# A change to a kernel

A Trainium2 kernel in Tile for eight cores. Each change is traced through the code before it is run; then its result is given, and at the end why.

## The inputs

From the reference program:

~~~python
kernel_name = 'mk_conv_preact_d2_conv_nchw256_c097e9'
~~~

The reference program's inputs, by name, type and shape, before any split over the cores:

~~~text
x: bfloat16 [4, 256, 64, 64]
L0_conv_cfc: bfloat16 [256, 2]
L0_conv_theta_w: bfloat16 [128, 256]
L0_conv_theta_b: bfloat16 [128]
L0_conv_phi_w: bfloat16 [128, 256]
L0_conv_phi_b: bfloat16 [128]
L0_conv_g_w: bfloat16 [128, 256]
L0_conv_g_b: bfloat16 [128]
L0_conv_out_w: bfloat16 [256, 128]
L0_conv_out_b: bfloat16 [256]
L1_conv_w_qkv: bfloat16 [768, 256]
L1_conv_w_out: bfloat16 [256, 256]
L1_conv_b_out: bfloat16 [256]
L1_conv_g: bfloat16 [256]
~~~

## The kernel

This version passes the check below.

~~~python
from concourse import mybir, masks
A = mybir.AluOpType
AF = mybir.ActivationFunctionType
AX = mybir.AxisListType
BF = mybir.dt.bfloat16
F32 = mybir.dt.float32
G8 = [list(range(8))]
NS = 4
EPS = 1e-5
ATT_SCALE = 32 ** -0.5 / 4096.0
def input_shard_spec():
    return {"x": (None, None, ("core_a", "core_b", "hbm"), None)}
class K:
    def __init__(self, tc, ins, outs, pool, wp, st, acc, wk):
        self.tc, self.nc, self.ins = tc, tc.nc, ins
        self.pool, self.wp = pool, wp
        self.stp, self.accp, self.wkp = st, acc, wk
        self.x = ins["x"].rearrange("n (t p) h w -> p n t (h w)", p=128)
        self.out = outs[0].rearrange("n (t p) h w -> p n t (h w)", p=128)
    def const(self, shape, dt, name):
        return self.pool.tile(shape, dt, name=name)
    ONE = {"qs", "ek", "v", "ekt", "eq", "qn", "qt", "cw", "allm", "lv", "rs", "at", "sq", "xn", "nq", "neg", "m8", "m1", "mb"}
    def tmp(self, shape, dt, name):
        return self.wp.tile(shape, dt, name=name, bufs=1 if name in self.ONE else 2)
    def ps(self, shape=(128, 512), dt=F32):
        return self.wkp.tile(list(shape), dt, name="wk")
    def gather(self, out, src, pat, stream):
        with self.tc.collective(
            replica_groups=G8, shared_outs=[out], sems=1, stream=stream
        ) as cc:
            (r,) = cc.sems
            inc = cc.remote_dma_broadcast_einops(out, src, remote_sem=r, repeat=pat)
            cc.wait_inc(r, inc, acquire=[out])
    def load(self):
        nc, ins = self.nc, self.ins
        self.xs = self.const([128, NS, 2, 512], BF, "xs")
        nc.sync.dma_start(out=self.xs[:, 0], in_=self.x[:, 0])
        self.w3 = self.const([128, 3, 256], BF, "w3")
        for k, nm in enumerate(("theta", "phi", "g")):
            nc.scalar.dma_start(out=self.w3[:, k, :], in_=ins[f"L0_conv_{nm}_w"][:, :])
        self.vb = self.const([128, 16], BF, "vb")
        vb = self.vb
        nc.vector.memset(vb[:], 0.0)
        def col(eng, k, nm, n):
            src = ins[nm]
            if n == 1:
                eng.dma_start(out=vb[:, k : k + 1], in_=src.rearrange("(p o) -> p o", o=1))
            else:
                eng.dma_start(out=vb[:, k : k + 2], in_=src.rearrange("(t p) -> p t", p=128))
        self.nc.scalar.dma_start(
            out=vb[:, 9:13].rearrange("p (t k) -> p t k", t=2),
            in_=ins["L0_conv_cfc"].rearrange("(t p) k -> p t k", p=128),
        )
        col(nc.scalar, 0, "L0_conv_theta_b", 1)
        col(nc.scalar, 1, "L0_conv_phi_b", 1)
        col(nc.gpsimd, 2, "L0_conv_g_b", 1)
        col(nc.gpsimd, 3, "L0_conv_out_b", 2)
        col(nc.gpsimd, 5, "L1_conv_b_out", 2)
        col(nc.gpsimd, 7, "L1_conv_g", 2)
    def load_rest(self):
        nc, ins = self.nc, self.ins
        for n in range(1, NS):
            nc.sync.dma_start(out=self.xs[:, n], in_=self.x[:, n])
        self.ow = self.const([128, 2, 128], BF, "ow")
        nc.sync.dma_start(out=self.ow[:], in_=ins["L0_conv_out_w"].rearrange("(k p) e -> p k e", p=128))
        self.wq = self.const([128, 6, 256], BF, "wq")
        nc.sync.dma_start(out=self.wq[:], in_=ins["L1_conv_w_qkv"].rearrange("(k p) c -> p k c", p=128))
        self.wo = self.const([128, 2, 256], BF, "wo")
        nc.sync.dma_start(out=self.wo[:], in_=ins["L1_conv_w_out"].rearrange("(k p) e -> p k e", p=128))
    def consts(self):
        nc = self.nc
        nc.scalar.preload_act_table_set("natural_log_exp_and_others")
        self.ident = self.const([128, 128], BF, "ident")
        masks.make_identity(nc, self.ident[:])
        self.bd = self.const([128, 128], F32, "bd")
        bd3 = self.bd[:].rearrange("p (g e) -> p g e", e=8)
        nc.gpsimd.memset(self.bd[:], 0.125)
        nc.gpsimd.affine_select(
            out=bd3, in_=bd3, compare_op=A.is_ge, fill=0.0, base=0,
            pattern=[[-8, 16], [0, 8]], channel_multiplier=1,
        )
        nc.gpsimd.affine_select(
            out=bd3, in_=bd3, compare_op=A.is_ge, fill=0.0, base=7,
            pattern=[[8, 16], [0, 8]], channel_multiplier=-1,
        )
        self.cst = self.const([128, 2], F32, "cst")
        nc.vector.memset(self.cst[:, 0:1], EPS)
        self.ones = self.const([128, 128], BF, "ones")
        nc.vector.memset(self.ones[:], 1.0)
        self.dmin = self.const([128, 1], F32, "dmin")
        nc.vector.memset(self.dmin[:], 1.0)
        self.fall = [self.const([128, 8], F32, f"fall{n}") for n in range(NS)]
        self.shift = [self.const([128, 1], F32, f"shift{n}") for n in range(NS)]
        self.avg = self.const([128, 128], BF, "avg")
        nc.vector.memset(self.avg[:], 1.0 / 256)
        self.avgf = self.const([128, 128], F32, "avgf")
        nc.vector.memset(self.avgf[:], 1.0 / 256)
        self.bdctx = [self.const([128, 2, 128], BF, f"bdctx{i}") for i in range(2)]
        for b in self.bdctx:
            nc.gpsimd.memset(b[:], 0.0)
        self.mine = [self.const([128, 4, 257], BF, f"mine{n}") for n in range(NS)]
        for n in range(NS):
            nc.gpsimd.memset(self.mine[n][:, :, 256:257], 1.0)
    def weights0(self):
        nc = self.nc
        self.vf = self.const([128, 16], F32, "vf")
        nc.vector.tensor_copy(self.vf[:], self.vb[:])
        self.w3t = self.const([128, 2, 384], BF, "w3t")
        for t in range(2):
            p = self.ps((128, 384), BF)
            for k in range(3):
                nc.tensor.transpose(p[:, k * 128 : k * 128 + 128], self.w3[:, k, t * 128 : t * 128 + 128], self.ident[:])
            nc.scalar.copy(self.w3t[:, t, :], p[:])
    def weights1(self):
        nc = self.nc
        self.owt = self.const([128, 256], BF, "owt")
        p = self.ps((128, 256), BF)
        for k in range(2):
            nc.tensor.transpose(p[:, k * 128 : k * 128 + 128], self.ow[:, k, :], self.ident[:])
        nc.scalar.copy(self.owt[:], p[:])
        p = self.ps((128, 4))
        for k in range(2):
            nc.tensor.matmul(p[:, k : k + 1], self.owt[:, k * 128 : k * 128 + 128], self.vb[:, 2:3], start=True, stop=True)
        self.ob = self.const([128, 2], F32, "ob")
        nc.vector.tensor_tensor(self.ob[:], p[:, 0:2], self.vf[:, 3:5], A.add)
    def weights2(self):
        nc = self.nc
        self.qvt = self.const([128, 2, 512], BF, "qvt")
        self.kt = self.const([128, 2, 256], BF, "kt")
        for t in range(2):
            p = self.ps((128, 768), BF)
            for j, k in enumerate((0, 1, 4, 5, 2, 3)):
                nc.tensor.transpose(p[:, j * 128 : j * 128 + 128], self.wq[:, k, t * 128 : t * 128 + 128], self.ident[:])
            nc.scalar.copy(self.qvt[:, t, :], p[:, 0:512])
            nc.scalar.copy(self.kt[:, t, :], p[:, 512:768])
        self.wot = self.const([128, 2, 256], BF, "wot")
        mw = self.const([128, 2], F32, "mw")
        for t in range(2):
            p = self.ps((128, 256), BF)
            for k in range(2):
                nc.tensor.transpose(p[:, k * 128 : k * 128 + 128], self.wo[:, k, t * 128 : t * 128 + 128], self.ident[:])
            nc.vector.tensor_reduce(mw[:, t : t + 1], p[:], AX.X, A.add)
            nc.vector.tensor_scalar(mw[:, t : t + 1], mw[:, t : t + 1], 1.0 / 256, 0.0, A.mult, A.add)
            nc.vector.tensor_scalar(self.wot[:, t, :], p[:], mw[:, t : t + 1], 0.0, A.subtract, A.add)
        p = self.ps((128, 4))
        nc.tensor.matmul(p[:, 0:2], self.avgf[:], self.vf[:, 5:7], start=True, stop=True)
        bs = self.const([128, 2], F32, "bs")
        nc.vector.tensor_copy(bs[:], p[:, 0:2])
        bm = self.const([128, 1], F32, "bm")
        nc.vector.tensor_tensor(bm[:], bs[:, 0:1], bs[:, 1:2], A.add)
        self.bc = self.const([128, 2], F32, "bc")
        nc.vector.tensor_scalar(self.bc[:], self.vf[:, 5:7], bm[:, 0:1], 0.0, A.subtract, A.add)
    def partial_stats(self, src, name, T):
        nc = self.nc
        s = self.tmp([128, T, 6], F32, name)
        for t in range(T):
            nc.vector.bn_stats(s[:, t, :], src[t])
        return s
    def gather_stats(self, s, name, T):
        g = self.tmp([128, T, 8, 6], F32, name)
        self.gather(g[:], s[:], "R p t f -> S p t R f", "st")
        return g
    def gate(self, g, name, T):
        nc = self.nc
        tt = nc.vector.tensor_tensor
        stt = nc.vector.scalar_tensor_tensor
        mv = self.tmp([128, T, 2], F32, name + "mv")
        for t in range(T):
            nc.vector.bn_aggr(mv[:, t, :], g[:, t].rearrange("p r f -> p (r f)"))
        ex = self.tmp([128, 2, T], F32, name + "ex")
        tt(ex[:, 1], mv[:, :, 0], mv[:, :, 0], A.mult)
        nc.vector.tensor_copy(ex[:, 0], mv[:, :, 0])
        tt(ex[:, 1], ex[:, 1], mv[:, :, 1], A.add)
        p = self.ps((128, 2, T))
        nc.tensor.matmul(p[:].rearrange("p k t -> p (k t)"), self.bd[:], ex[:].rearrange("p k t -> p (k t)"), start=True, stop=True)
        c = self.tmp([128, 8, T], F32, name + "c")
        vk, g2, d, wc, a, b, a1, b1 = (c[:, i, :] for i in range(8))
        uw = self.tmp([128, 2, T], F32, name + "uw")
        nc.vector.tensor_scalar(vk, mv[:, :, 1], 4096.0 / 4095.0, 0.0, A.mult, A.add)
        gm = self.tmp([128, 2, T], F32, name + "gm")
        nc.vector.tensor_copy(gm[:], p[:])
        tt(g2, gm[:, 0], gm[:, 0], A.mult)
        stt(uw[:, 0], gm[:, 1], EPS, g2, A.add, A.subtract)
        stt(uw[:, 1], uw[:, 0], EPS, vk, A.mult, A.add)
        rr = self.tmp([128, 2, T], F32, name + "rr")
        nc.scalar.activation(rr[:], uw[:], AF.Ln)
        nc.scalar.activation(rr[:], rr[:], AF.Exp, scale=-0.5)
        S = T // 2
        cf = self.vf[:, 9:13].rearrange("p (t k) -> p t k", t=2)
        tt(d, mv[:, :, 0], gm[:, 0], A.subtract)
        for s in range(S):
            sl = slice(2 * s, 2 * s + 2)
            tt(d[:, sl], d[:, sl], cf[:, :, 0], A.mult)
            tt(wc[:, sl], uw[:, 1, sl], cf[:, :, 1], A.mult)
        tt(wc, wc, rr[:, 1], A.mult)
        tt(wc, wc, d, A.add)
        tt(wc, wc, rr[:, 0], A.mult)
        nc.vector.tensor_scalar(wc, wc, -80.0, -1.0, A.max, A.mult)
        nc.scalar.activation(wc, wc, AF.Exp)
        stt(b, gm[:, 0], -1.0, rr[:, 0], A.mult, A.mult)
        nc.vector.tensor_scalar(wc, wc, 1.0, 0.0, A.add, A.add)
        nc.vector.reciprocal(wc, wc)
        tt(a, rr[:, 0], wc, A.mult)
        tt(b, b, wc, A.mult)
        return a, b, a1, b1
    def residual(self, n, co, o):
        nc = self.nc
        a, b, a1, b1 = co
        sl = slice(o, o + 2)
        nc.vector.tensor_scalar(a1[:, sl], a[:, sl], 1.0, 0.0, A.add, A.add)
        nc.vector.tensor_tensor(b1[:, sl], b[:, sl], self.ob[:], A.add)
        for t in range(2):
            nc.vector.tensor_scalar(self.xr[n][:, t, :], self.xs[:, n, t, :], a1[:, o + t : o + t + 1], b1[:, o + t : o + t + 1], A.mult, A.add)
    def norm_max(self, src, dst):
        nc = self.nc
        q = self.tmp([128, 512], BF, "nq")
        view = q[:] if len(src.shape) == 2 else q[:].rearrange("p (k e) -> p k e", e=128)
        nc.vector.tensor_tensor(view, src, src, A.mult)
        p = self.ps()
        nc.tensor.matmul(p[:], self.ones[:], q[:], start=True, stop=True)
        nc.vector.tensor_reduce(dst, p[:], AX.X, A.max)
    def project(self, n, co, o):
        nc = self.nc
        a, b = co[:2]
        s = self.tmp([128, 2, 512], BF, "s")
        for t in range(2):
            nc.vector.tensor_scalar(s[:, t, :], self.xs[:, n, t, :], a[:, o + t : o + t + 1], b[:, o + t : o + t + 1], A.mult, A.add)
        yield 1
        m = self.mine[n]
        p = self.ps()
        for t in range(2):
            nc.tensor.matmul(p[:], self.w3t[:, t, 128:256], s[:, t, :], start=t == 0, stop=t == 1)
        nc.scalar.activation(m[:, :, 0:128], p[:].rearrange("p (k e) -> p k e", e=128), AF.Identity, bias=self.vf[:, 1:2])
        nrm = self.tmp([128, 2], F32, "nrm")
        yield 1
        self.norm_max(m[:, :, 0:128], nrm[:, 0:1])
        p = self.ps()
        for k in range(4):
            for t in range(2):
                nc.tensor.matmul(p[:, k * 128 : k * 128 + 128], s[:, t, k * 128 : k * 128 + 128], self.w3t[:, t, 256:384], start=t == 0, stop=t == 1)
        nc.vector.tensor_copy(m[:, :, 128:256], p[:].rearrange("p (k e) -> p k e", e=128))
        yield 1
        p = self.ps()
        for t in range(2):
            nc.tensor.matmul(p[:], self.w3t[:, t, 0:128], s[:, t, :], start=t == 0, stop=t == 1)
        nc.scalar.activation(self.th[n][:], p[:], AF.Identity, bias=self.vf[:, 0:1])
        ev = self.ev[n]
        srcs = [m[:, k, :] for k in range(4)]
        dsts = [e[:] for e in ev]
        pats = ["R p f -> S p R f"] * 4
        srcs.insert(1, nrm[:, 0:1])
        dsts.insert(1, self.fall[n][:])
        pats.insert(1, "R p f -> S p (R f)")
        with self.tc.collective(replica_groups=G8, shared_outs=dsts, sems=5, stream="kv") as cc:
            incs = [
                cc.remote_dma_broadcast_einops(dsts[k], srcs[k], remote_sem=cc.sems[k], repeat=pats[k])
                for k in range(5)
            ]
            for k in range(5):
                cc.wait_inc(cc.sems[k], incs[k], acquire=[dsts[k]])
        yield 1
        self.norm_max(self.th[n][:], nrm[:, 1:2])
        yield 2
        sh = self.shift[n]
        nc.vector.tensor_reduce(nrm[:, 0:1], self.fall[n][:], AX.X, A.max)
        nc.vector.tensor_tensor(sh[:], nrm[:, 0:1], nrm[:, 1:2], A.add)
        nc.vector.tensor_scalar(sh[:], sh[:], -0.505, 60.0, A.mult, A.add)
        nc.vector.tensor_scalar(sh[:], sh[:], 0.0, 0.0, A.min, A.add)
        self.residual(n, co, o)
        yield 1
    LA = 2
    def row_max(self, n, half):
        nc = self.nc
        neg = self.tmp([1, 256], BF, "neg")
        for i in range(2):
            b = half * 256 + i * 128
            m8 = self.tmp([128, 8], F32, "m8")
            for q in range(8):
                p = self.ps((128, 4, 128))
                nc.tensor.matmul(
                    p[:], self.th[n][:, b : b + 128], self.ev[n][q // 2][:, 4 * (q % 2) : 4 * (q % 2) + 4, 0:128],
                    start=True, stop=True,
                )
                nc.vector.tensor_reduce(m8[:, q : q + 1], p[:], AX.XY, A.max)
            m = self.tmp([128, 1], F32, "m1")
            nc.vector.tensor_reduce(m[:], m8[:], AX.X, A.max)
            mb = self.tmp([128, 1], BF, "mb")
            nc.vector.tensor_scalar(mb[:], m[:], -1.0, 0.0, A.mult, A.add)
            p = self.ps((1, 128), BF)
            nc.tensor.transpose(p[:], mb[:], self.ident[:])
            nc.vector.tensor_copy(neg[:, i * 128 : i * 128 + 128], p[:])
        return neg
    def attention(self, n, safe=False):
        nc = self.nc
        th, ev = self.th[n], self.ev[n]
        js = [(k, 2 * r) for k in range(4) for r in range(4)]
        for half in range(2):
            acc = self.accp.tile([128, 2, 129], F32, name="acc")
            self.acc[n, half] = acc
            pes = {}
            if safe:
                neg = self.row_max(n, half)
            def qk(j):
                k, r = js[j]
                sp = self.stp.tile([128, 2, 256], F32, name="st")
                for u in range(2):
                    nc.tensor.matmul(sp[:, u, :], ev[k][:, r + u, 0:128], th[:, half * 256 : half * 256 + 256], start=True, stop=not safe)
                    if safe:
                        nc.tensor.matmul(sp[:, u, :], self.ones[0:1, :], neg[:], start=False, stop=True)
                pe = self.wp.tile([128, 2, 256], BF, name="pe", bufs=6)
                if safe:
                    nc.scalar.activation(pe[:], sp[:], AF.Exp)
                else:
                    nc.scalar.activation(pe[:], sp[:], AF.Exp, bias=self.shift[n][:, 0:1])
                pes[j] = pe
            for j in range(self.LA):
                qk(j)
            for j in range(16):
                if j + self.LA < 16:
                    qk(j + self.LA)
                k, r = js[j]
                for u in range(2):
                    for i in range(2):
                        nc.tensor.matmul(
                            acc[:, i, :], pes[j][:, u, i * 128 : i * 128 + 128], ev[k][:, r + u, 128:257],
                            start=j == 0 and u == 0 and i == 0, stop=j == 15 and u == 1, skip_group_check=True,
                        )
                yield
            self.done.add((n, half))
    def layer(self, n, safe=False):
        nc = self.nc
        tt = nc.vector.tensor_tensor
        stt = nc.vector.scalar_tensor_tensor
        x1 = self.tmp([128, 2, 512], BF, "x1")
        st = self.tmp([128, 28], F32, "s1")
        s = st[:, 0:24].rearrange("p (t h f) -> p t h f", t=2, h=2)
        for half in range(2):
            while (n, half) not in self.done:
                yield 1
            av = self.acc[n, half]
            rec = self.tmp([128, 2, 1], F32, "rec")
            den = st[:, 24 + 2 * half : 26 + 2 * half]
            nc.vector.tensor_scalar(den, av[:, :, 128], 1e-30, 0.0, A.max, A.add)
            nc.vector.reciprocal(rec[:, :, 0], den)
            nt = self.tmp([128, 2, 128], BF, "nt")
            tt(nt[:], av[:, :, 0:128], rec[:].to_broadcast([128, 2, 128]), A.mult)
            yield 2
            p = self.ps((128, 256), BF)
            for i in range(2):
                nc.tensor.transpose(p[:, i * 128 : i * 128 + 128], nt[:, i, :], self.ident[:])
            nl = self.tmp([128, 256], BF, "nl")
            nc.vector.tensor_copy(nl[:], p[:])
            yield 2
            hs = slice(half * 256, half * 256 + 256)
            p = self.ps((128, 2, 256))
            for t in range(2):
                nc.tensor.matmul(p[:, t, :], self.owt[:, t * 128 : t * 128 + 128], nl[:], start=True, stop=True)
            tt(x1[:, :, hs], p[:], self.xr[n][:, :, hs], A.add)
            for t in range(2):
                nc.vector.bn_stats(s[:, t, half, :], x1[:, t, hs])
        gg = self.tmp([128, 8, 28], F32, "g1")
        self.gather(gg[:], st[:], "R p f -> S p R f", "st")
        yield 6
        mv = self.tmp([128, 2, 2], F32, "mv1")
        for t in range(2):
            nc.vector.bn_aggr(mv[:, t, :], gg[:, :, 12 * t : 12 * t + 12])
        ex = self.tmp([128, 2, 2], F32, "ex1")
        tt(ex[:, 1], mv[:, :, 0], mv[:, :, 0], A.mult)
        nc.vector.tensor_copy(ex[:, 0], mv[:, :, 0])
        tt(ex[:, 1], ex[:, 1], mv[:, :, 1], A.add)
        yield 2
        p = self.ps((128, 4))
        nc.tensor.matmul(p[:], self.bd[:], ex[:].rearrange("p k t -> p (k t)"), start=True, stop=True)
        gm = self.tmp([128, 2, 2], F32, "gm1")
        nc.vector.tensor_copy(gm[:].rearrange("p k t -> p (k t)"), p[:])
        r = self.tmp([128, 2], F32, "r1")
        tt(r[:], gm[:, 0], gm[:, 0], A.mult)
        stt(r[:], gm[:, 1], EPS, r[:], A.add, A.subtract)
        yield 3
        nc.scalar.activation(r[:], r[:], AF.Ln)
        nc.scalar.activation(r[:], r[:], AF.Exp, scale=-0.5)
        nb = self.tmp([128, 2], F32, "nb1")
        stt(nb[:], gm[:, 0], -1.0, r[:], A.mult, A.mult)
        xn = self.tmp([128, 2, 512], BF, "xn")
        for t in range(2):
            nc.vector.tensor_scalar(xn[:, t, :], x1[:, t, :], r[:, t : t + 1], nb[:, t : t + 1], A.mult, A.add)
        yield 2
        msg = self.tmp([128, 2, 34], F32, "msg")
        ek = self.tmp([128, 2, 512], BF, "ek")
        nm = self.tmp([128, 2], F32, "nm")
        for h in range(2):
            p = self.ps()
            for t in range(2):
                nc.tensor.matmul(p[:], self.kt[:, t, h * 128 : h * 128 + 128], xn[:, t, :], start=t == 0, stop=t == 1)
            nc.vector.tensor_reduce(msg[:, h, 33:34], p[:], AX.X, A.max)
            nc.vector.tensor_scalar(nm[:, h : h + 1], msg[:, h, 33:34], -1.0, 0.0, A.mult, A.add)
            yield 2
            nc.scalar.activation(ek[:, h, :], p[:], AF.Exp, bias=nm[:, h : h + 1], accum_out=msg[:, h, 32:33])
        v = self.tmp([128, 4, 256], BF, "v")
        qs = self.tmp([128, 4, 8, 32], F32, "qs")
        qm = self.tmp([128, 4, 8, 1], F32, "qm")
        for k in range(4):
            p = self.ps()
            for t in range(2):
                nc.tensor.matmul(p[:], xn[:, t, k * 128 : k * 128 + 128], self.qvt[:, t, :], start=t == 0, stop=t == 1)
            yield 1
            nc.scalar.copy(v[:, k, :], p[:, 256:512])
            q = p[:, 0:256].rearrange("p (h d) -> p h d", d=32)
            nc.vector.tensor_reduce(qm[:, k, :, 0], q, AX.X, A.max)
            tt(qs[:, k], q, qm[:, k].to_broadcast([128, 8, 32]), A.subtract)
        yield 1
        ekt = self.tmp([128, 4, 256], BF, "ekt")
        p = self.ps((128, 4, 256), BF)
        for k in range(4):
            for h in range(2):
                nc.tensor.transpose(p[:, k, h * 128 : h * 128 + 128], ek[:, h, k * 128 : k * 128 + 128], self.ident[:])
        yield 1
        nc.vector.tensor_copy(ekt[:], p[:])
        yield 2
        p = self.ps((128, 2, 128))
        for h in range(2):
            for k in range(4):
                nc.tensor.matmul(p[:, h, :], ekt[:, k, h * 128 : h * 128 + 128], v[:, k, h * 128 : h * 128 + 128], start=k == 0, stop=k == 3)
        for j in range(4):
            sl = slice(32 * j, 32 * j + 32)
            nc.vector.tensor_copy(msg[sl, :, 0:32], p[sl, :, 32 * j : 32 * j + 32])
        allm = self.tmp([128, 8, 2, 34], F32, "allm")
        self.gather(allm[:], msg[:], "R p h f -> S p R h f", "cx")
        eq = self.tmp([128, 4, 8, 32], BF, "eq")
        nc.scalar.activation(eq[:], qs[:], AF.Exp)
        yield 1
        qd = self.tmp([128, 32, 1], F32, "qd")
        eq3 = eq[:].rearrange("p k h d -> p (k h) d")
        nc.vector.tensor_reduce(qd[:, :, 0], eq3, AX.X, A.add)
        nc.vector.reciprocal(qd[:], qd[:])
        qn = self.tmp([128, 32, 32], BF, "qn")
        tt(qn[:], eq3, qd[:].to_broadcast([128, 32, 32]), A.mult)
        yield 4
        qt = self.tmp([128, 2, 512], BF, "qt")
        p = self.ps((128, 2, 512), BF)
        qf = qn[:].rearrange("p (k h) d -> p k (h d)", k=4)
        for k in range(4):
            for h in range(2):
                nc.tensor.transpose(p[:, h, k * 128 : k * 128 + 128], qf[:, k, h * 128 : h * 128 + 128], self.ident[:])
        yield 1
        nc.scalar.copy(qt[:], p[:])
        M = self.tmp([128, 2], F32, "M")
        nc.vector.tensor_reduce(M[:], allm[:, :, :, 33].rearrange("p r h -> p h r"), AX.X, A.max)
        w = self.tmp([128, 8, 2, 1], F32, "w")
        for h in range(2):
            nc.vector.tensor_scalar(w[:, :, h, 0], allm[:, :, h, 33], M[:, h : h + 1], 0.0, A.subtract, A.add)
        yield 2
        nc.scalar.activation(w[:], w[:], AF.Exp)
        cw = self.tmp([128, 8, 2, 33], F32, "cw")
        tt(cw[:], allm[:, :, :, 0:33], w[:].to_broadcast([128, 8, 2, 33]), A.mult)
        cs = self.tmp([128, 2, 33], F32, "cs")
        nc.vector.tensor_reduce(cs[:], cw[:].rearrange("p r h e -> p h e r"), AX.X, A.add)
        kr = self.tmp([128, 2, 1], F32, "kr")
        nc.vector.reciprocal(kr[:], cs[:, :, 32:33])
        nc.vector.tensor_scalar(kr[:], kr[:], ATT_SCALE, 0.0, A.mult, A.add)
        bdc = self.bdctx[n % 2]
        for j in range(4):
            sl = slice(32 * j, 32 * j + 32)
            tt(bdc[sl, :, 32 * j : 32 * j + 32], cs[sl, :, 0:32], kr[sl].to_broadcast([32, 2, 32]), A.mult)
        yield 5
        at = self.tmp([128, 2, 512], BF, "at")
        for h in range(2):
            p = self.ps()
            nc.tensor.matmul(p[:], bdc[:, h, :], qt[:, h, :], start=True, stop=True)
            nc.vector.tensor_copy(at[:, h, :], p[:])
        yield 3
        if not safe:
            dm = self.tmp([128, 1], F32, "dm")
            nc.vector.tensor_reduce(dm[:], gg[:, :, 24:28], AX.XY, A.min)
            tt(self.dmin[:], self.dmin[:], dm[:], A.min)
        yb = self.tmp([128, 2, 512], BF, "yb")
        sq = self.tmp([128, 2, 512], BF, "sq")
        for t in range(2):
            p = self.ps()
            for h in range(2):
                nc.tensor.matmul(p[:], self.wot[:, h, t * 128 : t * 128 + 128], at[:, h, :], start=h == 0, stop=h == 1)
            yield 1
            nc.scalar.activation(yb[:, t, :], p[:], AF.Identity, bias=self.bc[:, t : t + 1])
            tt(sq[:, t, :], yb[:, t, :], yb[:, t, :], A.mult)
        yield 2
        p = self.ps()
        for t in range(2):
            nc.tensor.matmul(p[:], self.avg[:], sq[:, t, :], start=t == 0, stop=t == 1)
        yield 1
        lv = self.tmp([128, 512], F32, "lv")
        nc.scalar.activation(lv[:], p[:], AF.Ln, bias=self.cst[:, 0:1])
        rs = self.tmp([128, 512], BF, "rs")
        nc.scalar.activation(rs[:], lv[:], AF.Exp, scale=-0.5)
        o = self.tmp([128, 2, 512], BF, "o")
        for t in range(2):
            tt(yb[:, t, :], yb[:, t, :], rs[:], A.mult)
            stt(o[:, t, :], yb[:, t, :], self.vf[:, 7 + t : 8 + t], x1[:, t, :], A.mult, A.add)
        allo = self.wp.tile([128, 2, 8, 512], BF, name="allo", bufs=2)
        self.gather(allo[:], o[:], "R p t f -> S p t R f", "out")
        for t in range(2):
            nc.sync.dma_start(out=self.out[:, n, t, :], in_=allo[:, t].rearrange("p r f -> p (r f)"))
        yield 1
    def head(self):
        with self.tc.manual_schedule():
            self.load()
            self.consts()
            s0 = self.partial_stats([self.xs[:, 0, t, :] for t in range(2)], "sa", 2)
            g0 = self.gather_stats(s0, "ga", 2)
            self.load_rest()
            self.weights0()
            self.weights1()
            c0 = self.gate(g0, "a", 2)
            for _ in self.project(0, c0, 0):
                pass
            sr = self.partial_stats([self.xs[:, n, t, :] for n in range(1, NS) for t in range(2)], "sb", 6)
            self.gr = self.gather_stats(sr, "gb", 6)
    def prep(self):
        cr = self.gate(self.gr, "b", 6)
        yield 4
        for n in range(1, NS):
            yield from self.project(n, cr, 2 * (n - 1))
            if n == 1:
                self.weights2()
                yield 1
    def main(self):
        self.acc, self.done = {}, set()
        gens = [[self.prep(), 4]]
        def advance():
            for e in list(gens):
                e[1] -= 1
                if e[1] <= 0:
                    w = next(e[0], None)
                    if w is None:
                        gens.remove(e)
                    else:
                        e[1] = w
        with self.tc.manual_schedule():
            for n in range(NS):
                gens.append([self.layer(n), 1])
                for _ in self.attention(n):
                    advance()
            while gens:
                advance()
    def flag(self):
        nc = self.nc
        row = self.tmp([128, 1], BF, "row")
        nc.vector.tensor_scalar(row[:], self.dmin[:], 1e-25, 0.0, A.is_lt, A.add)
        p = self.ps((1, 4))
        nc.tensor.matmul(p[:, 0:1], row[:], self.ones[:, 0:1], start=True, stop=True)
        f = self.tmp([1, 1], mybir.dt.int32, "flag")
        nc.vector.tensor_copy(f[:], p[:, 0:1])
        return nc.values_load(f[0:1, 0:1], min_val=0, max_val=128)
    def redo(self):
        with self.tc.manual_schedule():
            for n in range(NS):
                for _ in self.attention(n, True):
                    pass
                for _ in self.layer(n, True):
                    pass
    def run(self):
        self.ev = [[self.const([128, 8, 257], BF, f"ev{n}_{k}") for k in range(4)] for n in range(NS)]
        self.th = [self.const([128, 512], BF, f"th{n}") for n in range(NS)]
        self.xr = [self.const([128, 2, 512], BF, f"xr{n}") for n in range(NS)]
        self.head()
        self.main()
        bad = self.flag()
        with self.tc.If(bad > 0):
            self.redo()
def kernel(tc, ins, outs):
    with (
        tc.sbuf_pool(name="const", bufs=1) as pool,
        tc.sbuf_pool(name="work", bufs=2) as wp,
        tc.psum_pool(name="st", bufs=3) as st,
        tc.psum_pool(name="acc", bufs=2) as acc,
        tc.psum_pool(name="wk", bufs=3) as wk,
    ):
        K(tc, ins, outs, pool, wp, st, acc, wk).run()
~~~

## The check

Each version is built for the chip and then run in the instruction-level simulator with its race detector on. The run must end, and the outputs must be finite and agree with the reference within bounds. A version can fail by a data race, a semaphore race, a deadlock, NaN or inf, wrong values, a read of memory that it has not written, or a refusal by the build. The simulator fills memory that was never written with NaN and refuses most reads of bytes that still belong to an earlier tile. Tile gives a tile its slot at its first write; tiles of one tag take their slots in the order in which the code first writes them, while other ready work may be reordered; a deadlock over slots is found when the kernel is built.

## Change 1, to the kernel above

~~~diff
--- before.py
+++ after.py
@@ -19,7 +19,7 @@
         self.out = outs[0].rearrange("n (t p) h w -> p n t (h w)", p=128)
     def const(self, shape, dt, name):
         return self.pool.tile(shape, dt, name=name)
-    ONE = {"qs", "ek", "v", "ekt", "eq", "qn", "qt", "cw", "allm", "lv", "rs", "at", "sq", "xn", "nq", "neg", "m8", "m1", "mb"}
+    ONE = {"qs", "ek", "v", "ekt", "eq", "qn", "qt", "cw", "allm", "lv", "rs", "at", "sq", "xn", "nq", "neg", "m8", "m1", "mb", "rq", "cs", "eks", "eqs", "css", "msgs", "allms", "nt", "nl", "kc", "qc"}
     def tmp(self, shape, dt, name):
         return self.wp.tile(shape, dt, name=name, bufs=1 if name in self.ONE else 2)
     def ps(self, shape=(128, 512), dt=F32):
@@ -85,12 +85,27 @@
         )
         self.cst = self.const([128, 2], F32, "cst")
         nc.vector.memset(self.cst[:, 0:1], EPS)
+        nc.vector.memset(self.cst[:, 1:2], -20.0)
+        self.blk = self.const([128, 128], BF, "blk")
+        blk3 = self.blk[:].rearrange("p (g e) -> p g e", e=32)
+        nc.gpsimd.memset(self.blk[:], 1.0)
+        nc.gpsimd.affine_select(
+            out=blk3, in_=blk3, compare_op=A.is_ge, fill=0.0, base=0,
+            pattern=[[-32, 4], [0, 32]], channel_multiplier=1,
+        )
+        nc.gpsimd.affine_select(
+            out=blk3, in_=blk3, compare_op=A.is_ge, fill=0.0, base=31,
+            pattern=[[32, 4], [0, 32]], channel_multiplier=-1,
+        )
+        self.vx = [self.const([128, 4, 2, 129], BF, f"vx{i}") for i in range(2)]
+        for v in self.vx:
+            nc.gpsimd.memset(v[:, :, :, 128:129], 1.0)
+        self.lo = self.const([128, NS, 6], F32, "lo")
+        self.hi = self.const([128, NS, 6], F32, "hi")
+        self.al = self.const([128, NS], F32, "al")
         self.ones = self.const([128, 128], BF, "ones")
         nc.vector.memset(self.ones[:], 1.0)
-        self.dmin = self.const([128, 1], F32, "dmin")
-        nc.vector.memset(self.dmin[:], 1.0)
         self.fall = [self.const([128, 8], F32, f"fall{n}") for n in range(NS)]
-        self.shift = [self.const([128, 1], F32, f"shift{n}") for n in range(NS)]
         self.avg = self.const([128, 128], BF, "avg")
         nc.vector.memset(self.avg[:], 1.0 / 256)
         self.avgf = self.const([128, 128], F32, "avgf")
@@ -125,14 +140,12 @@
         nc.vector.tensor_tensor(self.ob[:], p[:, 0:2], self.vf[:, 3:5], A.add)
     def weights2(self):
         nc = self.nc
-        self.qvt = self.const([128, 2, 512], BF, "qvt")
-        self.kt = self.const([128, 2, 256], BF, "kt")
+        self.qkv = self.const([128, 2, 768], BF, "qkv")
         for t in range(2):
             p = self.ps((128, 768), BF)
-            for j, k in enumerate((0, 1, 4, 5, 2, 3)):
-                nc.tensor.transpose(p[:, j * 128 : j * 128 + 128], self.wq[:, k, t * 128 : t * 128 + 128], self.ident[:])
-            nc.scalar.copy(self.qvt[:, t, :], p[:, 0:512])
-            nc.scalar.copy(self.kt[:, t, :], p[:, 512:768])
+            for k in range(6):
+                nc.tensor.transpose(p[:, k * 128 : k * 128 + 128], self.wq[:, k, t * 128 : t * 128 + 128], self.ident[:])
+            nc.scalar.copy(self.qkv[:, t, :], p[:])
         self.wot = self.const([128, 2, 256], BF, "wot")
         mw = self.const([128, 2], F32, "mw")
         for t in range(2):
@@ -210,12 +223,12 @@
         nc.vector.tensor_scalar(a1[:, sl], a[:, sl], 1.0, 0.0, A.add, A.add)
         nc.vector.tensor_tensor(b1[:, sl], b[:, sl], self.ob[:], A.add)
         for t in range(2):
-            nc.vector.tensor_scalar(self.xr[n][:, t, :], self.xs[:, n, t, :], a1[:, o + t : o + t + 1], b1[:, o + t : o + t + 1], A.mult, A.add)
+            nc.gpsimd.tensor_scalar(self.xr[n][:, t, :], self.xs[:, n, t, :], a1[:, o + t : o + t + 1], b1[:, o + t : o + t + 1], A.mult, A.add)
     def norm_max(self, src, dst):
         nc = self.nc
         q = self.tmp([128, 512], BF, "nq")
         view = q[:] if len(src.shape) == 2 else q[:].rearrange("p (k e) -> p k e", e=128)
-        nc.vector.tensor_tensor(view, src, src, A.mult)
+        nc.gpsimd.tensor_tensor(view, src, src, A.mult)
         p = self.ps()
         nc.tensor.matmul(p[:], self.ones[:], q[:], start=True, stop=True)
         nc.vector.tensor_reduce(dst, p[:], AX.X, A.max)
@@ -261,11 +274,12 @@
         yield 1
         self.norm_max(self.th[n][:], nrm[:, 1:2])
         yield 2
-        sh = self.shift[n]
+        al = self.al[:, n : n + 1]
         nc.vector.tensor_reduce(nrm[:, 0:1], self.fall[n][:], AX.X, A.max)
-        nc.vector.tensor_tensor(sh[:], nrm[:, 0:1], nrm[:, 1:2], A.add)
-        nc.vector.tensor_scalar(sh[:], sh[:], -0.505, 60.0, A.mult, A.add)
-        nc.vector.tensor_scalar(sh[:], sh[:], 0.0, 0.0, A.min, A.add)
+        nc.vector.tensor_tensor(nrm[:, 0:1], nrm[:, 0:1], nrm[:, 1:2], A.add)
+        nc.vector.tensor_scalar(nrm[:, 0:1], nrm[:, 0:1], 0.505 / 105.0, 1.0, A.mult, A.max)
+        nc.vector.reciprocal(al, nrm[:, 0:1])
+        nc.vector.tensor_scalar(self.ths[n][:], self.th[n][:], al, 0.0, A.mult, A.add)
         self.residual(n, co, o)
         yield 1
     LA = 2
@@ -292,7 +306,7 @@
         return neg
     def attention(self, n, safe=False):
         nc = self.nc
-        th, ev = self.th[n], self.ev[n]
+        th, ev = (self.th if safe else self.ths)[n], self.ev[n]
         js = [(k, 2 * r) for k in range(4) for r in range(4)]
         for half in range(2):
             acc = self.accp.tile([128, 2, 129], F32, name="acc")
@@ -311,7 +325,7 @@
                 if safe:
                     nc.scalar.activation(pe[:], sp[:], AF.Exp)
                 else:
-                    nc.scalar.activation(pe[:], sp[:], AF.Exp, bias=self.shift[n][:, 0:1])
+                    nc.scalar.activation(pe[:], sp[:], AF.Exp, bias=-30.0)
                 pes[j] = pe
             for j in range(self.LA):
                 qk(j)
@@ -332,14 +346,14 @@
         tt = nc.vector.tensor_tensor
         stt = nc.vector.scalar_tensor_tensor
         x1 = self.tmp([128, 2, 512], BF, "x1")
-        st = self.tmp([128, 28], F32, "s1")
-        s = st[:, 0:24].rearrange("p (t h f) -> p t h f", t=2, h=2)
+        st = self.tmp([128, 24], F32, "s1")
+        s = st[:].rearrange("p (t h f) -> p t h f", t=2, h=2)
         for half in range(2):
-            while (n, half) not in self.done:
+            while not safe and (n, half) not in self.done:
                 yield 1
             av = self.acc[n, half]
             rec = self.tmp([128, 2, 1], F32, "rec")
-            den = st[:, 24 + 2 * half : 26 + 2 * half]
+            den = self.lo[:, n, 2 * half : 2 * half + 2]
             nc.vector.tensor_scalar(den, av[:, :, 128], 1e-30, 0.0, A.max, A.add)
             nc.vector.reciprocal(rec[:, :, 0], den)
             nt = self.tmp([128, 2, 128], BF, "nt")
@@ -358,9 +372,9 @@
             tt(x1[:, :, hs], p[:], self.xr[n][:, :, hs], A.add)
             for t in range(2):
                 nc.vector.bn_stats(s[:, t, half, :], x1[:, t, hs])
-        gg = self.tmp([128, 8, 28], F32, "g1")
+        gg = self.tmp([128, 8, 24], F32, "g1")
         self.gather(gg[:], st[:], "R p f -> S p R f", "st")
-        yield 6
+        yield 5
         mv = self.tmp([128, 2, 2], F32, "mv1")
         for t in range(2):
             nc.vector.bn_aggr(mv[:, t, :], gg[:, :, 12 * t : 12 * t + 12])
@@ -376,7 +390,7 @@
         r = self.tmp([128, 2], F32, "r1")
         tt(r[:], gm[:, 0], gm[:, 0], A.mult)
         stt(r[:], gm[:, 1], EPS, r[:], A.add, A.subtract)
-        yield 3
+        yield 1
         nc.scalar.activation(r[:], r[:], AF.Ln)
         nc.scalar.activation(r[:], r[:], AF.Exp, scale=-0.5)
         nb = self.tmp([128, 2], F32, "nb1")
@@ -384,39 +398,103 @@
         xn = self.tmp([128, 2, 512], BF, "xn")
         for t in range(2):
             nc.vector.tensor_scalar(xn[:, t, :], x1[:, t, :], r[:, t : t + 1], nb[:, t : t + 1], A.mult, A.add)
+        yield 3
+        at = self.tmp([128, 2, 512], BF, "at")
+        yield from (self.mix_safe if safe else self.mix)(n, xn, at)
+        yield from self.finish(n, x1, at)
+    def mix(self, n, xn, at):
+        nc = self.nc
+        tt = nc.vector.tensor_tensor
+        ek = self.tmp([128, 4, 256], BF, "ek")
+        vx = self.vx[n % 2]
+        for c in range(2):
+            kc = self.tmp([128, 2, 256], F32, "kc")
+            for u in range(2):
+                k = 2 * c + u
+                p = self.ps()
+                for t in range(2):
+                    nc.tensor.matmul(p[:], xn[:, t, k * 128 : k * 128 + 128], self.qkv[:, t, 256:768], start=t == 0, stop=t == 1)
+                nc.vector.tensor_scalar(kc[:, u, :], p[:, 0:256], 60.0, 0.0, A.min, A.add)
+                nc.scalar.copy(vx[:, k, :, 0:128], p[:, 256:512].rearrange("p (h e) -> p h e", h=2))
+                yield 1
+            nc.scalar.activation(ek[:, 2 * c : 2 * c + 2, :], kc[:], AF.Exp)
         yield 2
-        msg = self.tmp([128, 2, 34], F32, "msg")
-        ek = self.tmp([128, 2, 512], BF, "ek")
-        nm = self.tmp([128, 2], F32, "nm")
+        p = self.ps((128, 2, 129))
+        for h in range(2):
+            for k in range(4):
+                nc.tensor.matmul(p[:, h, :], ek[:, k, h * 128 : h * 128 + 128], vx[:, k, h, :], start=k == 0, stop=k == 3)
+        msg = self.tmp([128, 2, 33], F32, "msg")
+        for j in range(4):
+            sl = slice(32 * j, 32 * j + 32)
+            nc.vector.tensor_copy(msg[sl, :, 0:32], p[sl, :, 32 * j : 32 * j + 32])
+        nc.vector.tensor_copy(msg[:, :, 32:33], p[:, :, 128:129])
+        allm = self.tmp([128, 8, 66], F32, "allm")
+        self.gather(allm[:], msg[:].rearrange("p h e -> p (h e)"), "R p f -> S p R f", "cx")
+        eq = self.tmp([128, 2, 512], BF, "eq")
+        rq = self.tmp([128, 2, 512], F32, "rq")
         for h in range(2):
             p = self.ps()
             for t in range(2):
-                nc.tensor.matmul(p[:], self.kt[:, t, h * 128 : h * 128 + 128], xn[:, t, :], start=t == 0, stop=t == 1)
+                nc.tensor.matmul(p[:], self.qkv[:, t, h * 128 : h * 128 + 128], xn[:, t, :], start=t == 0, stop=t == 1)
+            qc = self.tmp([128, 512], F32, "qc")
+            nc.vector.tensor_scalar(qc[:], p[:], 60.0, -23.0, A.min, A.max)
+            nc.scalar.activation(eq[:, h, :], qc[:], AF.Exp, accum_out=self.hi[:, n, h : h + 1])
+            yield 1
+        yield 1
+        for h in range(2):
+            p = self.ps()
+            nc.tensor.matmul(p[:], self.blk[:], eq[:, h, :], start=True, stop=True)
+            nc.scalar.activation(rq[:, h, :], p[:], AF.Ln, scale=2.061153622438558e-09)
+            nc.scalar.activation(rq[:, h, :], rq[:, h, :], AF.Exp, scale=-1.0, bias=self.cst[:, 1:2], accum_out=self.hi[:, n, 2 + h : 3 + h])
+            yield 1
+        cs = self.tmp([128, 2, 33], F32, "cs")
+        nc.vector.tensor_reduce(cs[:].rearrange("p h e -> p (h e)"), allm[:].rearrange("p r f -> p f r"), AX.X, A.add)
+        nc.vector.tensor_scalar(self.lo[:, n, 4:6], cs[:, :, 32], 1e-30, 0.0, A.max, A.add)
+        nc.vector.tensor_copy(self.hi[:, n, 4:6], cs[:, :, 32])
+        kr = self.tmp([128, 2, 1], F32, "kr")
+        nc.vector.reciprocal(kr[:, :, 0], self.lo[:, n, 4:6])
+        nc.vector.tensor_scalar(kr[:], kr[:], ATT_SCALE, 0.0, A.mult, A.add)
+        bdc = self.bdctx[n % 2]
+        for j in range(4):
+            sl = slice(32 * j, 32 * j + 32)
+            tt(bdc[sl, :, 32 * j : 32 * j + 32], cs[sl, :, 0:32], kr[sl].to_broadcast([32, 2, 32]), A.mult)
+        yield 3
+        for h in range(2):
+            p = self.ps()
+            nc.tensor.matmul(p[:], bdc[:, h, :], eq[:, h, :], start=True, stop=True)
+            tt(at[:, h, :], p[:], rq[:, h, :], A.mult)
+        yield 2
+    def mix_safe(self, n, xn, at):
+        nc = self.nc
+        tt = nc.vector.tensor_tensor
+        msg = self.tmp([128, 2, 34], F32, "msgs")
+        ek = self.tmp([128, 2, 512], BF, "eks")
+        nm = self.tmp([128, 2], F32, "nm")
+        for h in range(2):
+            p = self.ps()
+            for t in range(2):
+                nc.tensor.matmul(p[:], self.qkv[:, t, 256 + h * 128 : 384 + h * 128], xn[:, t, :], start=t == 0, stop=t == 1)
             nc.vector.tensor_reduce(msg[:, h, 33:34], p[:], AX.X, A.max)
             nc.vector.tensor_scalar(nm[:, h : h + 1], msg[:, h, 33:34], -1.0, 0.0, A.mult, A.add)
-            yield 2
             nc.scalar.activation(ek[:, h, :], p[:], AF.Exp, bias=nm[:, h : h + 1], accum_out=msg[:, h, 32:33])
         v = self.tmp([128, 4, 256], BF, "v")
         qs = self.tmp([128, 4, 8, 32], F32, "qs")
         qm = self.tmp([128, 4, 8, 1], F32, "qm")
         for k in range(4):
             p = self.ps()
-            for t in range(2):
-                nc.tensor.matmul(p[:], xn[:, t, k * 128 : k * 128 + 128], self.qvt[:, t, :], start=t == 0, stop=t == 1)
-            yield 1
+            for c, o in enumerate((0, 512)):
+                for t in range(2):
+                    nc.tensor.matmul(p[:, c * 256 : c * 256 + 256], xn[:, t, k * 128 : k * 128 + 128], self.qkv[:, t, o : o + 256], start=t == 0, stop=t == 1)
             nc.scalar.copy(v[:, k, :], p[:, 256:512])
             q = p[:, 0:256].rearrange("p (h d) -> p h d", d=32)
             nc.vector.tensor_reduce(qm[:, k, :, 0], q, AX.X, A.max)
             tt(qs[:, k], q, qm[:, k].to_broadcast([128, 8, 32]), A.subtract)
-        yield 1
         ekt = self.tmp([128, 4, 256], BF, "ekt")
         p = self.ps((128, 4, 256), BF)
         for k in range(4):
             for h in range(2):
                 nc.tensor.transpose(p[:, k, h * 128 : h * 128 + 128], ek[:, h, k * 128 : k * 128 + 128], self.ident[:])
-        yield 1
         nc.vector.tensor_copy(ekt[:], p[:])
-        yield 2
         p = self.ps((128, 2, 128))
         for h in range(2):
             for k in range(4):
@@ -424,36 +502,32 @@
         for j in range(4):
             sl = slice(32 * j, 32 * j + 32)
             nc.vector.tensor_copy(msg[sl, :, 0:32], p[sl, :, 32 * j : 32 * j + 32])
-        allm = self.tmp([128, 8, 2, 34], F32, "allm")
+        allm = self.tmp([128, 8, 2, 34], F32, "allms")
         self.gather(allm[:], msg[:], "R p h f -> S p R h f", "cx")
-        eq = self.tmp([128, 4, 8, 32], BF, "eq")
+        eq = self.tmp([128, 4, 8, 32], BF, "eqs")
         nc.scalar.activation(eq[:], qs[:], AF.Exp)
-        yield 1
         qd = self.tmp([128, 32, 1], F32, "qd")
         eq3 = eq[:].rearrange("p k h d -> p (k h) d")
         nc.vector.tensor_reduce(qd[:, :, 0], eq3, AX.X, A.add)
         nc.vector.reciprocal(qd[:], qd[:])
         qn = self.tmp([128, 32, 32], BF, "qn")
         tt(qn[:], eq3, qd[:].to_broadcast([128, 32, 32]), A.mult)
-        yield 4
         qt = self.tmp([128, 2, 512], BF, "qt")
         p = self.ps((128, 2, 512), BF)
         qf = qn[:].rearrange("p (k h) d -> p k (h d)", k=4)
         for k in range(4):
             for h in range(2):
                 nc.tensor.transpose(p[:, h, k * 128 : k * 128 + 128], qf[:, k, h * 128 : h * 128 + 128], self.ident[:])
-        yield 1
         nc.scalar.copy(qt[:], p[:])
         M = self.tmp([128, 2], F32, "M")
         nc.vector.tensor_reduce(M[:], allm[:, :, :, 33].rearrange("p r h -> p h r"), AX.X, A.max)
         w = self.tmp([128, 8, 2, 1], F32, "w")
         for h in range(2):
             nc.vector.tensor_scalar(w[:, :, h, 0], allm[:, :, h, 33], M[:, h : h + 1], 0.0, A.subtract, A.add)
-        yield 2
         nc.scalar.activation(w[:], w[:], AF.Exp)
         cw = self.tmp([128, 8, 2, 33], F32, "cw")
         tt(cw[:], allm[:, :, :, 0:33], w[:].to_broadcast([128, 8, 2, 33]), A.mult)
-        cs = self.tmp([128, 2, 33], F32, "cs")
+        cs = self.tmp([128, 2, 33], F32, "css")
         nc.vector.tensor_reduce(cs[:], cw[:].rearrange("p r h e -> p h e r"), AX.X, A.add)
         kr = self.tmp([128, 2, 1], F32, "kr")
         nc.vector.reciprocal(kr[:], cs[:, :, 32:33])
@@ -462,17 +536,15 @@
         for j in range(4):
             sl = slice(32 * j, 32 * j + 32)
             tt(bdc[sl, :, 32 * j : 32 * j + 32], cs[sl, :, 0:32], kr[sl].to_broadcast([32, 2, 32]), A.mult)
-        yield 5
-        at = self.tmp([128, 2, 512], BF, "at")
         for h in range(2):
             p = self.ps()
             nc.tensor.matmul(p[:], bdc[:, h, :], qt[:, h, :], start=True, stop=True)
             nc.vector.tensor_copy(at[:, h, :], p[:])
-        yield 3
-        if not safe:
-            dm = self.tmp([128, 1], F32, "dm")
-            nc.vector.tensor_reduce(dm[:], gg[:, :, 24:28], AX.XY, A.min)
-            tt(self.dmin[:], self.dmin[:], dm[:], A.min)
+        yield 1
+    def finish(self, n, x1, at):
+        nc = self.nc
+        tt = nc.vector.tensor_tensor
+        stt = nc.vector.scalar_tensor_tensor
         yb = self.tmp([128, 2, 512], BF, "yb")
         sq = self.tmp([128, 2, 512], BF, "sq")
         for t in range(2):
@@ -543,8 +615,20 @@
                 advance()
     def flag(self):
         nc = self.nc
+        c = self.tmp([128, 4], F32, "fl")
+        nc.vector.tensor_reduce(c[:, 0:1], self.lo[:], AX.XY, A.min)
+        nc.vector.tensor_reduce(c[:, 1:2], self.hi[:], AX.XY, A.max)
+        nc.vector.tensor_reduce(c[:, 2:3], self.al[:], AX.X, A.min)
+        nc.vector.tensor_scalar(c[:, 0:1], c[:, 0:1], 1e-25, 0.0, A.is_lt, A.add)
+        nc.vector.tensor_scalar(c[:, 1:2], c[:, 1:2], 1e25, 0.0, A.is_gt, A.add)
+        nc.vector.tensor_scalar(c[:, 2:3], c[:, 2:3], 1.0, 0.0, A.is_lt, A.add)
+        nc.vector.tensor_reduce(c[:, 3:4], c[:, 0:3], AX.X, A.max)
+        self.fgo = self.tmp([128, 8], F32, "fgo")
+        self.gather(self.fgo[:], c[:, 3:4], "R p f -> S p (R f)", "st")
+    def decide(self):
+        nc = self.nc
         row = self.tmp([128, 1], BF, "row")
-        nc.vector.tensor_scalar(row[:], self.dmin[:], 1e-25, 0.0, A.is_lt, A.add)
+        nc.vector.tensor_reduce(row[:], self.fgo[:], AX.X, A.max)
         p = self.ps((1, 4))
         nc.tensor.matmul(p[:, 0:1], row[:], self.ones[:, 0:1], start=True, stop=True)
         f = self.tmp([1, 1], mybir.dt.int32, "flag")
@@ -560,10 +644,12 @@
     def run(self):
         self.ev = [[self.const([128, 8, 257], BF, f"ev{n}_{k}") for k in range(4)] for n in range(NS)]
         self.th = [self.const([128, 512], BF, f"th{n}") for n in range(NS)]
+        self.ths = [self.const([128, 512], BF, f"ths{n}") for n in range(NS)]
         self.xr = [self.const([128, 2, 512], BF, f"xr{n}") for n in range(NS)]
         self.head()
         self.main()
-        bad = self.flag()
+        self.flag()
+        bad = self.decide()
         with self.tc.If(bad > 0):
             self.redo()
 def kernel(tc, ins, outs):
~~~

### Trace

1. Hunks in order.
- `ONE` gains rq, cs, eks, eqs, css, msgs, allms, nt, nl, kc and qc (one slot each).
- `consts` adds cst column 1, blk, two vx, lo, hi and al, and drops dmin and shift.
- `weights2` merges qvt and kt into `qkv` [128,2,768].
- `residual` and `norm_max` move an elementwise operation each to GpSimd.
- `project` replaces the shift by a scale `al` and writes `ths`.
- `attention` reads ths with `bias=-30.0`.
- `layer` drops dmin, shrinks s1 and g1, and is split into mix, mix_safe and finish.
- `flag` now gathers fgo; `decide` reads it. `run` adds four ths tiles.

2. GpSimd operands. `nc.gpsimd.tensor_scalar(self.xr[n][:, t, :], self.xs[...], a1..., b1...)` has its output, input and pointer scalars in SBUF; a1 and b1 are slices of the work tile c. In `norm_max`, src is `m[:, :, 0:128]` or `self.th[n][:]`, both SBUF, and the output is nq. The PSUM page bars GpSimd only from PSUM, and no PSUM operand appears here. Legal.

3. Scale instead of shift. `nrm[:, 0:1]` is written by the reduce over fall, then summed with nrm column 1 (written by the second `norm_max`), scaled with a floor of 1, and its reciprocal goes to `al[:, n]`. `ths[n]` is written before `attention(n)` reads it: for n=0 in `head`, for n≥1 inside `prep`. Does code order hold for n≥1? `prep` starts in gens and attention(0) alone yields 32 times. Its waits are 4 at the start, 4 after the gate, then 1,1,1,1,2,1 per project and 1 after weights2. Project 1 ends near advance 15, project 2 near 23 and project 3 near 30. ths[3] is therefore written well before attention(3). Closed.

4. Weight columns. The transposes now keep the order k=0..5, so q is at 0:256, k at 256:512 and v at 512:768. `mix` reads `256:768` for k and v and `h*128` for q; `mix_safe` reads `256 + h * 128 : 384 + h * 128` for k and `(0, 512)` for q and v. All agree. The transpose PSUM tile is 768 × 2 = 1536 bytes, one bank.

5. `mix` arithmetic. `p` is (128,2,129) F32, 1032 bytes, within a bank. Group h=0 finishes k=3 before h=1 raises `start`, so clearing the bank's bits harms no open group. Column 128 of vx is memset to 1.0 and the copy writes only `0:128`, so it is defined. Its sum is the denominator per k channel, and `msg` column 32 takes it. allm has 66 columns = 2×33, matching cs.

6. Query normalisation. blk is 1 inside each 32-block. Ln with scale 2.06e-9 = e^-20 gives ln(S) − 20; Exp of its negative plus the bias −20 gives 1/S. `cst[:, 1:2]` is written in `consts`. A clamp at 60 puts S at no more than 32·e^60, near 3.7e27, finite. `at` is then context × eq / S. Correct on typical data.

7. Flag. lo columns 0:4 come from den of both halves and 4:6 from `mix`; hi columns 0:2, 2:4 and 4:6 from `mix`; al from all four projections. All are written before `flag`. c columns 0:3 are written before column 3 reads them. A max of zeros gives 0 on every core, and the gather makes the decision common to all of them.

8. Redo. `while not safe and ...` skips the wait, but `attention(n, True)` has run to its end first, so acc exists. Its p, ek and v tags have distinct names where shapes differ.

9. SBUF space. The kernel keeps every old safe-path tile (qs, ekt, qn, qt, cw, v) and adds fast-path ones. Does it fit? Const bytes per partition, small tiles padded to 32:
- xs 8192, w3 1536, vb 32, ow 512, wq 3072, wo 1024: 14368.
- ident 256, bd 512, cst 32, ones 256, fall 128, avg 256, avgf 512, bdctx 1024, mine 8224: 25568.
- vf 64, w3t 1536, owt 512, ob 32, qkv 3072, wot 1024, mw/bs/bm/bc 128: 31936.
- ev 16 × 4112 = 65792, th 4096, xr 8192: 110016.
- blk 256, vx 4128, lo 96, hi 96, al 32, ths 4096: 118720.

10. Work pool, with slot counts applied.
- Statistics and gate tiles: sa 128, ga 768, sb 320, gb 2304, a-tiles 448, b-tiles 1024: 4992.
- nq 1024, s 4096, nrm 64, neg 512, m8/m1/mb 96, pe 6144, x1 4096: 21024.
- s1 192, rec 64, nt 512, nl 512, g1 1536, five small pairs 320, xn 2048: 26208.
- mix: ek 2048, kc 2048, msg 576, allm 2112, eq 2048, rq 4096, qc 2048, cs 288, kr 64: 41536.
- mix_safe: msgs 288, eks 2048, nm 64, v 2048, qs 4096, qm 256, ekt 2048, allms 2176, eqs 2048, qd 256, qn 2048, qt 2048, M 64, w 128, cw 2112, css 288: 63552.
- at 2048, yb 4096, sq 2048, lv 2048, rs 1024, o 4096: 78912.
- allo 2 × 16384 = 32768, plus fl, fgo, row and flag 256: 111936.
The total is 118720 + 111936 = 230656 bytes.

11. Against the limit. The SBUF page gives 224 KiB active less 16 KiB of descriptor scratch, about 208 KiB = 212992 bytes. The total is 17664 over, and even the full 229376 is exceeded. The same sum for the kernel before the change gives const 110176 and work 98528, 208704 in all, which fits with 4288 to spare. The difference is about 21952: ths 4096, vx 4128, blk and small tiles, rq 4096, kc, qc, eks and eqs 2048 each, and allms 2176, less about 1.8 KiB saved by the single nt, nl and cs and the smaller g1. Both pools are opened once in `kernel` and stay open throughout, and a tag holds its own slots, so tiles used only in `mix_safe` do not share bytes with those of `mix`. The two paths' distinct names are most of what makes the work sum grow; const grows as well.

12. Other refusals. `bias=-30.0` is an immediate, and the ScalarE page allows immediate biases. How the builder holds that constant is not shown. The `row` reduction writes bf16 with max, no accumulation.

13. Weighing. The dataflow, column layout, flag and PSUM groups close. The overflow of SBUF is met at build time, before any simulation, and does not depend on a schedule. Forecast: the build refuses the kernel for lack of SBUF space. The remaining doubt is whether the allocator could reuse bytes between tags, which nothing printed supports.

Verdict before the run: the build refuses it (chance of passing: 14 in 100).

### Result

The version was refused by the build.

~~~text
ValueError: Not enough space for pool "work" with 109.3125 kb per partition, max_allocated=0 in MemoryType.SB. There was 91.53125 kb per partition left
Pool allocated at kernel.py:703
~~~

## Trying a fix

Steps 9 to 11 found it: "109.3125 kb" is their work sum of 111936 bytes, while "91.53125 kb" leaves 93728. A repair must save 18208 bytes; tiles only `mix_safe` uses can take tags idle or already read there, keeping the fast path and its buffers unchanged.

~~~diff
--- before.py
+++ after.py
@@ -469,5 +469,5 @@
         tt = nc.vector.tensor_tensor
         msg = self.tmp([128, 2, 34], F32, "msgs")
-        ek = self.tmp([128, 2, 512], BF, "eks")
+        ek = self.tmp([128, 2, 512], BF, "ek")
         nm = self.tmp([128, 2], F32, "nm")
         for h in range(2):
@@ -478,6 +478,6 @@
             nc.vector.tensor_scalar(nm[:, h : h + 1], msg[:, h, 33:34], -1.0, 0.0, A.mult, A.add)
             nc.scalar.activation(ek[:, h, :], p[:], AF.Exp, bias=nm[:, h : h + 1], accum_out=msg[:, h, 32:33])
-        v = self.tmp([128, 4, 256], BF, "v")
-        qs = self.tmp([128, 4, 8, 32], F32, "qs")
+        v = self.tmp([128, 4, 256], BF, "kc")
+        qs = self.tmp([128, 4, 8, 32], F32, "rq")
         qm = self.tmp([128, 4, 8, 1], F32, "qm")
         for k in range(4):
@@ -490,5 +490,5 @@
             nc.vector.tensor_reduce(qm[:, k, :, 0], q, AX.X, A.max)
             tt(qs[:, k], q, qm[:, k].to_broadcast([128, 8, 32]), A.subtract)
-        ekt = self.tmp([128, 4, 256], BF, "ekt")
+        ekt = self.tmp([128, 4, 256], BF, "qc")
         p = self.ps((128, 4, 256), BF)
         for k in range(4):
@@ -505,5 +505,5 @@
         allm = self.tmp([128, 8, 2, 34], F32, "allms")
         self.gather(allm[:], msg[:], "R p h f -> S p R h f", "cx")
-        eq = self.tmp([128, 4, 8, 32], BF, "eqs")
+        eq = self.tmp([128, 4, 8, 32], BF, "eq")
         nc.scalar.activation(eq[:], qs[:], AF.Exp)
         qd = self.tmp([128, 32, 1], F32, "qd")
@@ -511,7 +511,7 @@
         nc.vector.tensor_reduce(qd[:, :, 0], eq3, AX.X, A.add)
         nc.vector.reciprocal(qd[:], qd[:])
-        qn = self.tmp([128, 32, 32], BF, "qn")
+        qn = self.tmp([128, 32, 32], BF, "s")
         tt(qn[:], eq3, qd[:].to_broadcast([128, 32, 32]), A.mult)
-        qt = self.tmp([128, 2, 512], BF, "qt")
+        qt = self.tmp([128, 2, 512], BF, "s")
         p = self.ps((128, 2, 512), BF)
         qf = qn[:].rearrange("p (k h) d -> p k (h d)", k=4)
@@ -526,7 +526,7 @@
             nc.vector.tensor_scalar(w[:, :, h, 0], allm[:, :, h, 33], M[:, h : h + 1], 0.0, A.subtract, A.add)
         nc.scalar.activation(w[:], w[:], AF.Exp)
-        cw = self.tmp([128, 8, 2, 33], F32, "cw")
+        cw = self.tmp([128, 8, 2, 33], F32, "rq")
         tt(cw[:], allm[:, :, :, 0:33], w[:].to_broadcast([128, 8, 2, 33]), A.mult)
-        cs = self.tmp([128, 2, 33], F32, "css")
+        cs = self.tmp([128, 2, 33], F32, "cs")
         nc.vector.tensor_reduce(cs[:], cw[:].rearrange("p r h e -> p h e r"), AX.X, A.add)
         kr = self.tmp([128, 2, 1], F32, "kr")
~~~

The shared tags save 18784 bytes, so work needs 93152 of 93728, with 576 spare. `qs` is read by the Exp before `cw` first writes the one `rq` slot, and `qn` and `qt` take the two `s` slots, so no slot wait closes a cycle. Gathered tiles keep their own tags. The remaining risk is a second fault hidden by the refusal, such as the immediate `bias=-30.0` or the values of the fast path. Chance of passing: 72 in 100.

The patched version passed the check.

The run confirms that the pools now fit and that the shared tags close no slot deadlock. Nothing printed shows whether the inputs took the `redo` arm, so the pass may not have tried the values that the safe path computes through the shared tags. The patched version was not run on a chip. The patch cures the fault and keeps the whole change. It gives up only separate slots on the safe path, where `cw` now waits for `qs`. The 576 bytes to spare are a count that the run did not report, and no hunk was tested alone.

## Why change 1 failed

The pools "const" and "work" are open together, and a tag keeps its slots, each as large as its largest tile, even when only `redo` uses it. The exact match between the tag sum and the message bears this out. Before the change one body of `layer` served `main` and `redo`, so both paths wrote the same tags; the split into `mix` and `mix_safe` ended most of that sharing between `xn` and `at` while const grew.

On a chip. The build refuses this version, so no program exists and nothing reaches a chip.

The trace in hindsight. The forecast was right. Steps 9 to 11 decided it, and the work sum of 111936 is exact.

Step 9 is false: "118720". The message implies 212992 − 93728 = 119264 if the limit is 212992. Rounding to 32 accounts for 384 of the missing 544: `mine` 96, `ev` 256 and `vx` 32. The other 160 are not explained by the printed lines.

The total of 230656 in step 10 inherits that const sum. Step 8 is false where it gives the `p` tiles distinct names: `ps` names every one of them "wk", whatever its shape, and they share that tag's slots. This did not touch the forecast.

Step 11 is false in two places. "17664 over" should be 18208. "about 1.8 KiB saved" should be 1568 bytes for `nt`, `nl`, `cs` and `g1`. Its spare of "4288" rests on an unrounded const sum too; rounding alone takes off 352.

The refusal settles the doubt in step 13: the allocator did not share bytes between tags. Step 12 left open how the builder holds `bias=-30.0`; the patched version keeps that line and passed.

To carry over. When a change adds a fast path and keeps the old one under new tile names, add up every tag times its slots over both paths, each tile rounded up to 32 bytes, against what the const pool leaves.
